# A change to a kernel

A Trainium2 kernel in raw Bass. Each change is traced through the code before it is run; then its result is given, and at the end why.

## The inputs

From the reference program:

~~~python
kernel_name = 'mk_conv_seq_d2_conv_nchw256_8c8d96'
~~~

The reference program's inputs, by name, type and shape:

~~~text
x: float32 [4, 256, 64, 64]
L0_conv_w1: float32 [128, 256, 7, 7]
L0_conv_b1: float32 [128]
L0_conv_w2: float32 [49, 128, 1, 1]
L0_conv_b2: float32 [49]
L1_conv_w1: float32 [64, 256, 1, 1]
L1_conv_g1: float32 [64]
L1_conv_b1: float32 [64]
L1_conv_w2: float32 [64, 64, 3, 3]
L1_conv_g2: float32 [64]
L1_conv_b2: float32 [64]
L1_conv_w3: float32 [256, 64, 1, 1]
L1_conv_g3: float32 [256]
L1_conv_b3: float32 [256]
~~~

## The kernel

This version passes the check below. Parts that the changes do not touch are left out, as marked.

~~~python
from contextlib import ExitStack
import numpy as np
import concourse.bass as bass
from concourse import mybir
F32 = mybir.dt.float32
F32R = mybir.dt.float32r
ALU = mybir.AluOpType
ACT = mybir.ActivationFunctionType
AX_X = mybir.AxisListType.X
P = 128
B, C, H, W = 4, 256, 64, 64
CB = C // P
K = 7
KK = K * K
KP = KK - 1
MID0 = 128
SH, SW = H // 2, W // 2
SPX = SH * SW
HALF = SPX // 2
HR = SH // 2
PAD = K // 2
NT = SH // 4
MID1 = 64
STEPS = 4 * B
EPS = 1e-5
PAIRS = 2 * B
XC = W + 2 * PAD + 2
XLEN = SH * XC + 6
NF = K * KP
BANK = 10 * KP
JN = SW // 4 + 1
SIG = 4 * JN * 16
TWO, ONE, MINUS, HALF1, MHALF, ZERO, INF = range(7)
TAPS = {TWO: (0, 1), ONE: (2, 3), MINUS: (4, 5), HALF1: (6, 7), MHALF: (8, 9), ZERO: (10, 11), INF: (12,)}
NW = 13
DIRECT = {0: 10, 3: 12, 4: 11}
PART, WHOLE = 0, 1
SUMS = {3: [(PART, 0, 4.0, 2, 0), (PART, 1, 4.0, 3, 1), (WHOLE, 0, 2.0, 1, 0),
# ... lines 39 to 43 left out
WHOLES = [t[1] for v in (3, 6) for t in SUMS[v] if t[0] == WHOLE]
MADE = {3: len(SUMS[3]), 6: len(SUMS[3]) + len(SUMS[6])}
WHOLE_AT = [n + 1 for n, t in enumerate(SUMS[3] + SUMS[6]) if t[0] == WHOLE]
ORDER = [(TWO, 0), (ONE, 0), (MINUS, 0), (TWO, 1), (ONE, 1), (MINUS, 1), (HALF1, 0), (MHALF, 0), (HALF1, 1), (MHALF, 1),
         (ZERO, 0), (INF, 0), (ZERO, 1), (INF, 1)]
BANKS = {TWO: 0, ONE: 1, MINUS: 2, HALF1: 1, MHALF: 2, ZERO: 0, INF: 1}
CHUNKS = len(ORDER)
NCHUNK = PAIRS * CHUNKS
RING = 5
XBUFS = 3
XT_SLOTS = 6
TBUFS = 2
SLOTS = CHUNKS // 2
LAG = 3
DRAIN = STEPS - LAG
PXB = 12 * SW
TSTRIDE = PXB + 4
PXSTRIDE = 2 * NT * TSTRIDE - 4
BANDS = P * (PXSTRIDE + 4)
WIN = 10
def window(h, t):
    return max(4 * t - PAD, HR * h), min(4 * t + 4 + PAD, HR * h + HR)
TILES = [[t for t in range(NT) if window(h, t)[0] < window(h, t)[1]] for h in range(2)]
UNITS = [(h, t) for h in range(2) for t in TILES[h]]
def chunk_of(k):
    s, c = divmod(k, CHUNKS)
    return s, ORDER[c][0], ORDER[c][1]
def chunk_at(s, point, cb):
    return CHUNKS * s + ORDER.index((point, cb))
BY_POOL = (ONE, MINUS)
def signals(k):
    mine = chunk_of(k)[1] in BY_POOL
    return sum((chunk_of(i)[1] in BY_POOL) == mine for i in range(k + 1))
(C_ONE, C_SUM, C_DIFF, C_TWO), C_HALF, C_MHALF, C_ZERO, C_INF, COMBOS = range(4), 7, 11, 15, 16, 17
def build(nc, x, w1, b1, w2, b2, v1, g1, c1, v2, g2, c2, v3, g3, c3, out):
    bands = nc.dram_tensor("bands", (2 * BANDS,), F32, kind="Internal").ap()
    x1_dram = nc.dram_tensor("x1_dram", (STEPS, CB, P, SPX), F32, kind="Internal").ap()
    y1_dram = nc.dram_tensor("y1_dram", (STEPS, MID1, SPX), F32, kind="Internal").ap()
    top = ExitStack()
    with top:
        def sem(name):
            return top.enter_context(nc.semaphore(name))
        def sb(stack, name, shape, dt=F32):
            return stack.enter_context(nc.sbuf_tensor(name, shape, dt))
        ps = top.enter_context(nc.psum_tensor("ps", [P, 8, 512], F32))
        psR = [ps[:, 3, :], ps[:, 4, :]]
        psXT, psB, psU = ps[:, 5, :], ps[:, 6, :], ps[:, 7, :]
        psW = [ps[:, 3, :], ps[:, 4, :], ps[:, 7, :], ps[:, 6, :]]
# ... lines 92 to 148 left out
        y = sb(l1, "y", [P, 8, SPX])
        v3_hi = sb(l1, "v3_hi", [P, 2, C], F32R)
        v3_lo = sb(l1, "v3_lo", [P, 2, C], F32R)
        stats = sb(l1, "stats", [P, 16, 6])
        sums = sb(l1, "sums", [P, 8])
# ... lines 154 to 174 left out
        vraw.close()
        vT = sb(h1s, "vT", [P, C])
        cov = sb(h1s, "cov", [P, P])
        quad = sb(h1s, "quad", [P, C])
        rest = sb(h1s, "rest", [P, 2 * MID1 * 9 - 2 * C - P])
        v2_hi = sb(h1s, "v2_hi", [P, 6, P], F32R)
        v2_lo = sb(h1s, "v2_lo", [P, 6, P], F32R)
        h1s.close()
        h2_hi = sb(l1, "h2_hi", [P, 8, SPX], F32R)
# ... lines 184 to 187 left out
        def x1_place(u):
            return y[:, 4:8, :] if u == 6 else x1in[:, (2, 3, 4, 5, 6, 1, None, 0)[u], :, :]
        def out_place(u):
            place = x1_place(u - 1) if u else y[:, 0:4, :]
            return place.rearrange("p i e -> p (i e)").rearrange("p (r c) -> p r c", c=W)
# ... lines 193 to 216 left out
        v_loaded = sem("v_loaded")
        y_loaded, borders, corners, vt_done, v_hi_done, v_lo_done = sem("y_loaded"), sem("borders"), sem("corners"), sem("vt_done"), sem("v_hi_done"), sem("v_lo_done")
        bn_dve, bn_pe, bn_act = sem("bn_dve"), sem("bn_pe"), sem("bn_act")
        relu1, h1_hi_done, h1_lo_done = sem("relu1"), sem("h1_hi_done"), sem("h1_lo_done")
        relu2, h2_lo_done = sem("relu2"), sem("h2_lo_done")
        c2_done, c2_copied, c2_stat = sem("c2_done"), sem("c2_copied"), sem("c2_stat")
        vT_done, center_done, cov_zero, centered = sem("vT_done"), sem("center_done"), sem("cov_zero"), sem("centered")
        hT_ps, hT_hi_done, hT_lo_done, gram_done = sem("hT_ps"), sem("hT_hi_done"), sem("hT_lo_done"), sem("gram_done")
        quad_ps, sums_ps = sem("quad_ps"), sem("sums_ps")
# ... lines 226 to 229 left out
        def schedule(q):
            conv = q // 2 if q < 2 * PAIRS else None
            first = SLOTS * q
            image = q - LAG if 0 <= q - LAG < STEPS else None
            tail = q - LAG - 1 if 0 <= q - LAG - 1 < STEPS else None
            coming = q - LAG + 1 if 0 <= q - LAG + 1 < STEPS else None
            soft = q // 2 - 1 if q % 2 == 0 and 0 <= q // 2 - 1 < PAIRS else None
            return conv, first, image, tail, coming, soft
        def image_parts(q, part):
            if q == 2 * PAIRS - 1:
                return tuple(range(SLOTS, 2 * SLOTS + 1)) if part == 2 * SLOTS else (part // 2,) if part % 2 else ()
            return (part,)
        def positions(flat, off, step):
            return bass.AP(tensor=flat.tensor, offset=flat.offset + off,
                           ap=[list(flat.ap[0]), [step, 4 * JN], [4 * JN * step, 8], [1, 2]])
        def packed(flat):
            return flat.rearrange("p (m g b) -> p m g b", g=8, b=2)
        def every_fourth(flat, t):
            return flat[:, 2 * t:2 * t + 8 * SH * JN - 6].rearrange("p (m b) -> p m b", b=2)[:, ::4, :]
        def xflat(i):
            return xbuf[:, i % XBUFS, :]
        def made(eng, k):
            eng.wait_ge(sig_pool if chunk_of(k)[1] in BY_POOL else sig_dve, signals(k))
        def split(k, i):
            return packed(ring[:, k % RING, i, :])
        def comb(s, i):
            return COMBOS * s + i + 1
        def last_unit(t):
            return max(i for i, (h, tt) in enumerate(UNITS) if tt == t)
        def band_cols(t):
            return (P if t == 0 else SW), (2 * P if t == NT - 1 else 3 * P - SW)
        def band_rows(t):
            lo, hi = band_cols(t)
            return slice((lo - SW) // SW, (hi - SW) // SW)
        def window_of(cols):
            return cols.rearrange("p (r f j) -> p r j f", f=4, j=8)
        def by_fours(tile):
            return tile.rearrange("p r (j f) -> p r j f", f=4)
# ... lines 268 to 277 left out
        def band_at(g, t):
            if g >= DRAIN:
                return band2_hi[:, t, :, :], band2_lo[:, t, :, :]
            return band_hi[:, t % 4, :, :], band_lo[:, t % 4, :, :]
        def xT_pair(g, pt):
            if g >= DRAIN:
                return xT2_hi[:, 2 * pt:2 * pt + 2, :], xT2_lo[:, 2 * pt:2 * pt + 2, :]
            at = (NT * g + 2 * pt) % XT_SLOTS
            return xT_hi[:, at:at + 2, :], xT_lo[:, at:at + 2, :]
# ... lines 287 to 296 left out
        def hT_bank(k):
            return ps[:, (0, 1, 4, 5)[k % 4], :]
        def f_banks(m):
            at = (0, 4, 6, 2)[m % 4]
            return ps[:, at:at + 2, :]
        def late(g, h):
            return 2 * g + h >= 2 * DRAIN - 1
        def raw_of(g, t):
            if g == STEPS - 1:
                return raw2[:, t, :] if t < 4 else raw[:, t - 4, :]
            return raw[:, t, :]
        def second(g, h):
            return g >= DRAIN - 1 and h == 1
        def psX(g, h):
            return [ps[:, 0, :], ps[:, 1, :]] if second(g, h) else [ps[:, 3, :], ps[:, 4, :]]
        def x1_of(g, h):
            return (x1_2, x1_2_hi, x1_2_lo) if second(g, h) else (x1, x1_hi, x1_lo)
        def y1_of(g):
            return y1_2 if g >= DRAIN and g % 2 else y1
        def before_half(g, h):
            if g >= DRAIN:
                return 2 * g + h - 1
            return None if second(g, h) else 2 * g + h
        turns = []
        def take(kind, g, i):
            late = [t for t in turns if t[4]]
            now = (kind, g, i) == ("proj", DRAIN - 1, 1) or g >= DRAIN
            turns.append((kind, g, i, (2, 5, 6, 7)[len(late) % 4] if now else 5 + len(turns) % 3, now))
        for q in range(2 * PAIRS):
            conv, first, image, tail, coming, soft = schedule(q)
            for kind, of, i in (("band", image, 0), ("x", image, 0), ("band", image, 1), ("band", image, 2),
                                ("proj", tail, 1), ("x", image, 1), ("band", image, 3), ("band", image, 4),
# ... lines 329 to 342 left out
        def turn_bank(kind, g, i):
            return ps[:, turns[turn_of[kind, g, i]][3], :]
# ... lines 345 to 359 left out
        def h1_part(h1, i, a):
            return h1[64 * a:64 * a + 64, i // 2, i % 2, a:a + SH, 1:SW + 1]
        def y_part(i, a):
            return y[64 * a:64 * a + 64, i, :].rearrange("p (r c) -> p r c", c=SW)
        def store_out(sp, u):
            n, cb = u // 2, u % 2
            for h in range(2):
                sp.wait_ge(f_out, 4 * u + 2 * h + 2)
                sp.dma_start(out[n, cb * P:(cb + 1) * P, 32 * h:32 * h + 32, :],
                             out_place(u)[:, 32 * h:32 * h + 32, :]).then_inc(out_stored, 16)
        def v2_of(rows, ty):
            at = (ty % 2) * 3 * MID1
            return psR[ty // 2][rows, at:at + 3 * MID1].rearrange("p (t m) -> p t m", m=MID1)
        def v2_blocks(v):
            even, odd = slice(0, MID1), slice(MID1, P)
            return [(v[even, 0:3, even], 1), (v[even, 0:3, odd], 0), (v[even, 3:6, odd], 2),
                    (v[odd, 0:3, even], 0), (v[odd, 3:6, even], 2), (v[odd, 3:6, odd], 1)]
        @block.sync
        def _(sp):
# ... lines 379 to 413 left out
            sp.wait_ge(bands_zero, 64)
            def load_xq(g, pt):
                if g > DRAIN:
                    sp.wait_ge(chunk_done, NCHUNK)
                elif pt >= 2:
                    sp.wait_ge(xt_done, 4 * g + pt - 1)
                elif g:
                    sp.wait_ge(xt_done, 4 * (g - 1) + pt + 3)
                else:
                    sp.wait_ge(chunk_done, 1)
                n, a = g // 4, (g // 2) % 2
                for cb in range(CB):
                    src = x[n, cb * P:(cb + 1) * P].rearrange("p (r a) w -> p r a w", a=2)[:, 8 * pt:8 * pt + 8, a, :]
                    if g > DRAIN:
                        sp.dma_start(xq2[:, pt, cb, :, :], src).then_inc(xq2_loaded[pt], 16)
                    else:
                        sp.dma_start(xq[:, pt % 2, cb, :, :], src).then_inc(xq_loaded[pt % 2], 16)
            def spill(s, first):
                sp.wait_ge(comb_done, comb(s, C_ZERO - 1 if first == 1 else C_INF))
                if s:
                    sp.wait_ge(add_done, 2 * s)
                cols = slice(1, 3) if first == 1 else slice(0, 4, 3)
                sp.dma_start(up[0:P - 2, cols, :], logit[2:P, cols, 0:3 * KP]).then_inc(spilled, 16)
                sp.dma_start(dn[2:P, cols, :], logit[0:P - 2, cols, BANK - 3 * KP:BANK]).then_inc(spilled, 16)
            def scatter(s):
                sp.wait_ge(probs_done, s + 1)
                for h in range(2):
                    if s > 1:
                        sp.wait_ge(raw_loaded[h], 16 * 2 * (s - 1))
                n = (K - 1) * SW + K
                for row in range(4):
                    dst = bass.AP(tensor=bands.tensor, offset=BANDS * (s % 2) + 32 * row * PXSTRIDE + (row + 1) * SW - PAD,
                                  ap=[[TSTRIDE, P], [8 * PXSTRIDE + 1, 4], [1, n]])
                    sp.dma_start(dst, wide[:, :, row, 0:n]).then_inc(scattered, 16)
            def load_raw(g, h):
                sp.wait_ge(scattered, 64 * (g // 2 + 1))
                if g == STEPS - 1:
                    sp.wait_ge(chunk_done, NCHUNK)
                    if h == 1:
                        sp.wait_ge(bt_done, NT * (g - 1) + 5)
                    place = raw2[:, :, :] if h == 0 else raw[:, 0:4, :]
                else:
                    if g:
                        sp.wait_ge(bt_done, NT * (g - 1) + (5 if h == 0 else NT))
                    else:
                        sp.wait_ge(chunk_done, 1)
                    place = raw[:, 4 * h:4 * h + 4, :]
                src = bass.AP(tensor=bands.tensor, offset=BANDS * (g // 2 % 2) + (8 * h + g % 2) * TSTRIDE,
                              ap=[[PXSTRIDE, P], [2 * TSTRIDE, 4], [1, PXB]])
                sp.dma_start(place, src).then_inc(raw2_loaded if g == STEPS - 1 and h == 0 else raw_loaded[h], 16)
            def store_y(g):
                sp.wait_ge(y1_done, 2 * g + 2)
                n, a, b = g // 4, (g // 2) % 2, g % 2
                if g >= STEPS - LAG:
                    sp.dma_start(y[64 * a:64 * a + 64, 2 * n + b, :], y1_of(g)[:, :, :].rearrange("m h e -> m (h e)")).then_inc(y1_stored[g % 2], 16)
                else:
                    sp.dma_start(y1_dram[g], y1[:, :, :].rearrange("m h e -> m (h e)")).then_inc(y1_stored[g % 2], 16)
            def load_y(i):
                n, a, b = i // 4, (i // 2) % 2, i % 2
                sp.wait_ge(y1_stored[i % 2], 16 * (i // 2 + 1))
                sp.dma_start(y[64 * a:64 * a + 64, 2 * n + b, :], y1_dram[i]).then_inc(y_loaded, 16)
            def half(q):
                conv, first, image, tail, coming, soft = schedule(q)
                if soft is not None:
                    spill(soft, 0)
                if image is not None:
                    load_xq(image, 2)
                if q % 2 == 1 and conv is not None:
                    load_x(2 * conv + XBUFS)
                if tail is not None:
                    store_y(tail)
                if image is not None:
                    load_xq(image, 3)
                if soft is not None:
                    scatter(soft)
                if q % 2 == 1 and conv is not None:
                    load_x(2 * conv + 1 + XBUFS)
                    spill(conv, 1)
                    if q == 2 * PAIRS - 1:
                        spill(conv, 0)
                if coming is not None:
                    load_xq(coming, 0)
                    load_raw(coming, 0)
                if q == 2 * PAIRS - 1:
                    for pt in range(2):
                        load_xq(DRAIN + 1, pt)
                if coming is not None:
                    load_xq(coming, 1)
                    load_raw(coming, 1)
                if q == 2 * PAIRS - 1:
                    scatter(conv)
            def load_v():
                sp.wait_ge(chunk_done, NCHUNK)
                sp.wait_ge(comb_done, COMBOS * PAIRS)
                for g in range(2):
                    sp.dma_start(v3raw[:, :, g, :], v3.rearrange("(b p) m x y -> p b (m x y)", p=P)).then_inc(v_loaded, 16)
                    sp.dma_start(v2raw[0:MID1, g, :], v2.rearrange("o i y x -> o (i y x)")).then_inc(v_loaded, 16)
            for q in range(2 * PAIRS):
                half(q)
            for pt in (2, 3):
                load_xq(DRAIN, pt)
            for pt in (2, 3):
                load_xq(DRAIN + 1, pt)
            for h in range(2):
                load_raw(DRAIN + 1, h)
            for h in range(2):
                load_raw(DRAIN + 2, h)
            load_v()
            store_y(DRAIN - 1)
            store_y(DRAIN)
            for i in range(4):
                load_y(i)
            store_y(DRAIN + 1)
            for i in range(4, STEPS - LAG):
                load_y(i)
            store_y(DRAIN + 2)
            for h in range(2):
                sp.wait_ge(x1_stored[h], 16 * STEPS)
            def load_x1(u):
                n, cb = u // 2, u % 2
                sp.dma_start(x1_place(u), x1_dram[4 * n:4 * n + 4, cb].rearrange("s p e -> p s e")).then_inc(x1_back[u], 16)
            sp.wait_ge(y1_stat, 2 * STEPS)
            for h in range(2):
                sp.wait_ge(y1_stored[h], 16 * STEPS // 2)
            for u in range(5):
                load_x1(u)
            sp.wait_ge(c2_done, 16)
            load_x1(5)
            sp.wait_ge(hT_ps, 16)
            sp.wait_ge(h2_lo_done, 8)
            load_x1(6)
            sp.wait_ge(sums_ps, 1)
            sp.wait_ge(bn_dve, BN3_READ)
            load_x1(7)
            for u in range(8):
                store_out(sp, u)
            sp.wait_ge(out_stored, 16 * 16)
        @block.gpsimd
        def _(pool):
# ... lines 553 to 579 left out
            def sig_lo(k):
                pool.wait_ge(sig_hi_done, k + 1)
                pool.tensor_tensor(split(k, 1), positions(whole[:, k % TBUFS, :], 0, 2), split(k, 0).bitcast(F32), ALU.subtract
                                   ).then_inc(sig_lo_done, 1)
# ... lines 584 to 599 left out
            def filter_lo(i):
                cb, j = divmod(i, len(WHOLES))
                pool.wait_ge(wsum_hi_done, i + 1)
                w = WHOLES[j]
                pool.tensor_tensor(w_lo[:, cb, w, :], wsum[:, i % 3, :], w_hi[:, cb, w, :].bitcast(F32), ALU.subtract
                                   ).then_inc(wsum_lo_done, 1)
# ... lines 606 to 631 left out
            pool.wait_ge(sig_lo_done, NCHUNK)
            for t in (v2_hi, v2_lo, v3_hi, v3_lo):
                pool.memset(t[:, :, :].bitcast(F32), 0.0).then_inc(corners, 1)
            pool.wait_ge(corners, 4)
# ... lines 636 to 659 left out
        def _(act):
            def copy(dst, src):
                return act.activation(dst, src, ACT.Copy)
            act.wait_ge(prep_pe, 3)
            for kb in range(CB):
                copy(v1pack[:, kb, 0:MID1], psXT[:, kb * MID1:(kb + 1) * MID1]).then_inc(v1_hi_done, 1)
            act.wait_ge(consts, 11)
            def sig_hi(k):
                made(act, k)
                if k >= RING:
                    act.wait_ge(chunk_done, k - RING + 1)
                copy(split(k, 0), positions(whole[:, k % TBUFS, :], 0, 2)).then_inc(sig_hi_done, 1)
            def whole_hi(i):
                cb, j = divmod(i, len(WHOLES))
                act.wait_ge(wmade, MADE[6] * cb + WHOLE_AT[j])
                copy(w_hi[:, cb, WHOLES[j], :], wsum[:, i % 3, :]).then_inc(wsum_hi_done, 1)
            for i in range(CB * K):
                cb, v = divmod(i, K)
                act.wait_ge(weff_done, i + 1)
                if v in DIRECT:
                    copy(w_hi[:, cb, DIRECT[v], :], psW[i % 4][:, 0:NF]).then_inc(whi_done, 1)
                if cb:
                    act.wait_ge(wmade, MADE[3] if v <= 3 else MADE[6])
                copy(wf[:, v, :], psW[i % 4][:, 0:NF]).then_inc(wf_done, 1)
                if 1 <= i <= RING - 3:
                    sig_hi(i - 1)
# ... lines 686 to 695 left out
            def x_hi(g, h):
                act.wait_ge(unit_done, len(UNITS) * g + (5 if h == 0 else 10))
                if before_half(g, h):
                    act.wait_ge(y_done, before_half(g, h))
                for cb in range(CB):
                    copy(x1_of(g, h)[1][:, cb, :], psX(g, h)[cb]).then_inc(x1_hi_done, 1)
            def x_out(g, h):
                if g >= DRAIN:
                    act.wait_ge(x1_stored[h], 16 * g)
                elif h == 1 and g < DRAIN - 1:
                    act.wait_ge(x1_stored[0], 16 * (g + 1))
                elif h == 0 and g:
                    act.wait_ge(x1_stored[1], 16 * g)
                for cb in range(CB):
                    if late(g, h):
                        act.wait_ge(x1_lo_done, 4 * g + 2 * h + cb + 1)
                    copy(x1_of(g, h)[0][:, cb, :], psX(g, h)[cb]).then_inc(x1_done, 1)
                act.wait_ge(x1_done, 4 * g + 2 * h + 2)
                act.dma_start(x1_dram[g][:, :, h * HALF:(h + 1) * HALF].rearrange("b p e -> p b e"),
                              x1_of(g, h)[0][:, :, :]).then_inc(x1_stored[h], 16)
            def xT(g, pt):
                act.wait_ge(xt_done, 4 * g + pt + 1)
                wait_xT(act, g, pt)
                copy(xT_pair(g, pt)[0], turn_bank("x", g, pt).rearrange("p (t c) -> p t c", c=C)).then_inc(xT_hi_done, 1)
            def bandhi(g, t):
                act.wait_ge(bt_done, NT * g + t + 1)
                wait_slot(act, g, t)
                lo, hi = band_cols(t)
                copy(by_fours(band_at(g, t)[0][:, band_rows(t), :]), window_of(turn_bank("band", g, t)[:, lo:hi])).then_inc(band_hi_done, 1)
            def yhalf(g, h):
                act.wait_ge(y_done, 2 * g + h + 1)
                if g > DRAIN:
                    act.wait_ge(y1_stored[g % 2], 16 * (g // 2))
                elif 0 < g < DRAIN:
                    act.wait_ge(y1_stored[(g - 1) % 2], 16 * ((g + 1) // 2))
                copy(y1_of(g)[:, h, :], turn_bank("proj", g, h)[MID1:P, :]).then_inc(yhalf_done, 1)
            def exponentials(s):
                act.wait_ge(sub_done, s + 1)
                act.activation(probs[:, :, :, 0], smx[:, 1, :].rearrange("p (w r) -> p w r", r=4), ACT.Exp, scale=-1.0).then_inc(exp_done, 1)
                act.activation(probs[:, :, :, 1:KK], probs[:, :, :, 1:KK], ACT.Exp).then_inc(exp_done, 1)
# ... lines 736 to 756 left out
            def half(q):
                conv, first, image, tail, coming, soft = schedule(q)
                for part in range(2 * SLOTS + 1):
                    if part == 0 and tail is not None:
                        x_hi(tail, 1)
                        x_out(tail, 1)
                    if part == 6 and tail is not None:
                        yhalf(tail, 1)
                    if image is not None:
                        for i in image_parts(q, part):
                            image_part(image, i)
                            if i == 11 and q == 2 * PAIRS - 1:
                                exponentials(PAIRS - 1)
                    if part == 6 and soft is not None:
                        exponentials(soft)
                    if part % 2 and conv is not None and 0 < first + part // 2 < NCHUNK - RING + 2:
                        sig_hi(first + part // 2 + RING - 2)
            def drain(g):
                x_hi(g - 1, 1)
                for t in range(NT):
                    if t % 2 == 0:
                        xT(g, t // 2)
                    if t == 2:
                        x_out(g - 1, 1)
                    if t == 3:
                        yhalf(g - 1, 1)
                    if t == 7:
                        x_hi(g, 0)
                    bandhi(g, t)
                x_out(g, 0)
                yhalf(g, 0)
            def prepare(parts):
                act.wait_ge(corners, 4)
                act.wait_ge(vt_done, 2)
                for a in parts:
                    rows = slice(64 * a, 64 * a + 64)
                    for dst, ty in v2_blocks(v2_hi)[3 * a:3 * a + 3]:
                        copy(dst, v2_of(rows, ty)).then_inc(v_hi_done, 1)
                    copy(v3_hi[rows, a, :], psR[1][rows, C:2 * C]).then_inc(v_hi_done, 1)
            for q in range(2 * PAIRS):
                half(q)
            for g in range(DRAIN, STEPS):
                drain(g)
            x_hi(STEPS - 1, 1)
            prepare((0,))
            yhalf(STEPS - 1, 1)
            x_out(STEPS - 1, 1)
            prepare((1,))
            copy(vT[:, :], psR[1][:, C:2 * C]).then_inc(vT_done, 1)
            def root(i, k):
                act.wait_ge(bn_dve, k)
                act.activation(mv[:, 8:10], mv[:, 6:8], ACT.Sqrt).then_inc(bn_act, 1)
            root(1, BN1_ROOT)
            act.wait_ge(bn_dve, BN1_END)
            act.wait_ge(y_loaded, 16 * (STEPS - LAG))
            act.wait_ge(unit_done, len(UNITS) * STEPS)
            for i in range(8):
                if i == 6:
                    for h in range(2):
                        act.wait_ge(y1_stored[h], 16 * STEPS // 2)
                act.activation(y[:, i, :], y[:, i, :], ACT.Relu, bias=shift[:, 0:1], scale=scale[:, 0:1]).then_inc(relu1, 1)
                act.wait_ge(relu1, i + 1)
                for a in range(2):
                    copy(h1_part(h1_hi, i, a), y_part(i, a)).then_inc(h1_hi_done, 1)
            act.wait_ge(h1_lo_done, 16)
            for k in range(16):
                act.wait_ge(c2_done, k + 1)
                copy(y[:, k // 2, (k % 2) * HALF:(k % 2 + 1) * HALF], ps[:, k % 8, :]).then_inc(c2_copied, 1)
            def hT_hi(k):
                act.wait_ge(hT_ps, k + 1)
                if k >= 2:
                    act.wait_ge(gram_done, k - 1)
                copy(hT[:, k % 2, :, 0:P], hT_bank(k).rearrange("p (t c) -> p t c", c=P)).then_inc(hT_hi_done, 1)
            root(2, BN2_ROOT)
            act.wait_ge(bn_dve, BN2_END)
            for i in range(8):
                if i == 0:
                    act.wait_ge(c2_copied, 16)
                act.activation(y[:, i, :], y[:, i, :], ACT.Relu, bias=shift[:, 1:2], scale=scale[:, 1:2],
                               accum_out=sums[:, i:i + 1]).then_inc(relu2, 1)
                if i:
                    for k in (2 * i - 2, 2 * i - 1):
                        hT_hi(k)
            for k in (14, 15):
                hT_hi(k)
            root(3, BN3_ROOT)
# ... lines 843 to 857 left out
        def _(pe):
            def mm3(dst, l_hi, l_lo, r_hi_, r_lo_, first, last, **kw):
                pe.matmul(dst, l_hi, r_hi_, start=first, stop=False, **kw)
                pe.matmul(dst, l_hi, r_lo_, start=False, stop=False, **kw)
                return pe.matmul(dst, l_lo, r_hi_, start=False, stop=last, **kw)
# ... lines 863 to 885 left out
            def conv_part(k, part):
# ... lines 887 to 902 left out
                for q, rho in todo[:cut] if part == 0 else todo[cut:]:
                    at = 16 * (JN * rho + q)
                    hi, lo = (ring[:, k % RING, i, at:at + P] for i in range(2))
                    w = taps[q]
                    mm = mm3(ps[:, BANKS[point], KP * rho:KP * rho + NF], hi, lo, w_hi[:, cb, w, :], w_lo[:, cb, w, :],
                             (cb, q, rho) == (0, 0, 0), (cb, q, rho) == (CB - 1, len(taps) - 1, 3), skip_group_check=True)
                if part == 1:
# ... lines 910 to 936 left out
            def unit(g, i):
# ... lines 938 to 945 left out
                pe.wait_ge(xT_lo_done, 4 * g + t // 2 + 1)
                lo, hi = window(h, t)
                win = slice(lo - (4 * t - PAD), hi - (4 * t - PAD))
                xs, bands_of = xT_pair(g, t // 2), band_at(g, t)
                for cb in range(CB):
                    cols = slice(cb * P, (cb + 1) * P)
                    mm = mm3(psX(g, h)[cb][:, (lo - HR * h) * SW:(hi - HR * h) * SW],
                             xs[0][:, t % 2, cols], xs[1][:, t % 2, cols], bands_of[0][:, win, :], bands_of[1][:, win, :],
                             first, t == TILES[h][-1], skip_group_check=True)
# ... lines 955 to 996 left out
            def half(q):
                conv, first, image, tail, coming, soft = schedule(q)
                for part in range(2 * SLOTS + 1):
                    if part == 5 and tail is not None:
                        proj(tail, 1)
                    if image is not None:
                        for i in image_parts(q, part):
                            image_part(image, i)
                    if conv is not None and part < 2 * SLOTS:
                        conv_part(first + part // 2, part % 2)
            def drain(g):
                for t in range(NT):
                    if t % 2 == 0:
                        x_T(g, t // 2)
                    if t == 2:
                        proj(g - 1, 1)
                    band_T(g, t)
                    if t >= 2:
                        unit(g, t - 2)
                unit(g, 6)
                proj(g, 0)
                for i in (7, 8, 9):
                    unit(g, i)
            def prepare():
                pe.wait_ge(v_loaded, 16 * 4)
                pe.wait_ge(x1_lo_done, 4 * STEPS - 2)
                pe.wait_ge(x1_done, 4 * STEPS - 2)
                for k in range(2):
                    for t in range(6 - 3 * k):
                        mm = pe.transpose(psR[k][:, t * MID1:(t + 1) * MID1], v2raw[0:MID1, :, 6 * k + t::9],
                                          ident[0:MID1, 0:MID1])
                    if k == 1:
                        for cb in range(CB):
                            mm = pe.transpose(psR[1][:, C + cb * P:C + (cb + 1) * P], v3raw[:, cb, :, :], ident[:, :])
                    mm.then_inc(vt_done, 1)
            for q in range(2 * PAIRS):
                half(q)
            for g in range(DRAIN, STEPS):
                drain(g)
            prepare()
            proj(STEPS - 1, 1)
            def average(k, col):
                pe.wait_ge(bn_dve, k)
                pe.matmul(ps[:, 7, 0:1], gavg[:, :], mv[:, col:col + 1], start=True, stop=True).then_inc(bn_pe, 1)
            pe.wait_ge(bn_dve, BN1_STAT)
            pe.matmul(ps[:, 7, 0:2], gavg[0:MID1, :], mv[0:MID1, 0:2], start=True, stop=True).then_inc(bn_pe, 1)
            pe.wait_ge(v_lo_done, 8)
            pe.wait_ge(v_hi_done, 8)
            pe.wait_ge(vT_done, 1)
            pe.wait_ge(borders, 8)
            for k in range(16):
                n1, b, h = k // 4, (k // 2) % 2, k % 2
                if k >= 8:
                    pe.wait_ge(c2_copied, k - 7)
                taps = sorted(range(6), key=lambda t: (b + t % 3 - 1) % 2)
                for i, t in enumerate(taps):
                    xb = b + t % 3 - 1
                    if k % 4 == 0:
                        pe.wait_ge(h1_lo_done, 4 * n1 + 2 * (xb % 2) + 2)
                    r0, c0 = HR * h + t // 3, 1 + xb // 2
                    src = n1, xb % 2, slice(r0, r0 + HR), slice(c0, c0 + SW)
                    mm = mm3(ps[:, k % 8, :], v2_hi[:, t, :], v2_lo[:, t, :],
                             h1_hi[:, src[0], src[1], src[2], src[3]], h1_lo[:, src[0], src[1], src[2], src[3]],
                             i == 0, i == 5)
                mm.then_inc(c2_done, 1)
            def warm(count):
                for i in range(count):
                    pe.matmul(ps[:, 3, :], v2_hi[:, 0, :], v2_hi[:, 0:4, :].rearrange("p t m -> p (t m)"), start=True, stop=True)
            pe.wait_ge(c2_copied, 12)
            warm(10)
            average(BN2_MEAN, 0)
            average(BN2_VAR, 4)
            warm(16)
            def hT_of(k):
                i, h = divmod(k, 2)
                pe.wait_ge(centered, 2 * i + 2)
                if k >= 4:
                    pe.wait_ge(hT_lo_done, k - 3)
                for t in range(4):
                    at = h * HALF + t * P
                    mm = pe.transpose(hT_bank(k)[:, t * P:(t + 1) * P], y[:, i, at:at + P], ident[:, :])
                mm.then_inc(hT_ps, 1)
            def gram(k):
                pe.wait_ge(hT_hi_done, k + 1)
                pe.wait_ge(hT_lo_done, k + 1)
                for t in range(4):
                    mm = pe.matmul(ps[:, 2, 0:2 * P], hT[:, k % 2, t, 0:P], hT[:, k % 2, t, :], start=(k, t) == (0, 0), stop=(k, t) == (15, 3))
                mm.then_inc(gram_done, 1)
            for k in range(16):
                hT_of(k)
                if k >= 2:
                    gram(k - 2)
            gram(14)
            gram(15)
            def last(m):
                u, h, a = m // 4, (m // 2) % 2, m % 2
                n, cb = u // 2, u % 2
                if m == 3:
                    pe.wait_ge(bn_dve, BN3_READ)
                elif m >= 4:
                    pe.wait_ge(f_added, m - 3)
                for b in range(2):
                    sub = 2 * n + b
                    pe.wait_ge(centered, 2 * sub + 2)
                    pe.wait_ge(h2_lo_done, sub + 1)
                    mm = mm3(f_banks(m)[:, b, :], v3_hi[:, a, cb * P:(cb + 1) * P], v3_lo[:, a, cb * P:(cb + 1) * P],
                             h2_hi[:, sub, h * HALF:(h + 1) * HALF], h2_lo[:, sub, h * HALF:(h + 1) * HALF], True, True)
                mm.then_inc(f_done, 1)
            last(0)
            pe.wait_ge(bn_dve, BN3_COV)
            pe.wait_ge(vT_done, 1)
            pe.matmul(ps[:, 3, 0:C], cov[:, :], vT[:, :], start=True, stop=True).then_inc(quad_ps, 1)
            last(1)
            pe.wait_ge(bn_dve, BN3_QUAD)
            for cb in range(CB):
                pe.matmul(ps[:, 3, C + 2 * cb:C + 2 * cb + 2], vT[:, cb * P:(cb + 1) * P], gm[:, 0:2], start=True, stop=True)
                mm = pe.matmul(ps[:, 3, C + 4 + cb:C + 5 + cb], quad[:, cb * P:(cb + 1) * P], gm[:, 15:16], start=True, stop=True)
            mm.then_inc(sums_ps, 1)
            for m in range(2, 32):
                last(m)
        @block.vector
        def _(dve):
            def minus(dst, a, b):
                return dve.tensor_tensor(dst, a, b, ALU.subtract)
            dve.wait_ge(consts, 11)
            dve.wait_ge(masked, 4)
            for i, cols in enumerate((ident[:, 14::16], ident[:, 0::16], ident[:, 0:16], ident[:, P - 16:P],
                                      ident[:, 15::16], ident[:, 1::16])):
                dve.tensor_reduce(edge[:, i:i + 1], cols, AX_X, ALU.add).then_inc(edge_done, 1)
            dve.wait_ge(edge_done, 6)
            dve.tensor_tensor(edge[:, 0:2], edge[:, 0:2], edge[:, 4:6], ALU.add).then_inc(edge_done, 1)
            dve.wait_ge(edge_done, 7)
            dve.tensor_scalar(edge[:, 0:4], edge[:, 0:4], -1.0, 1.0, ALU.mult, ALU.add).then_inc(edge_done, 1)
            dve.wait_ge(edge_done, 8)
            for f in range(4):
                if f < PAD:
                    dve.tensor_copy(inside[:, f, 0:PAD - f], edge[:, 2:3].to_broadcast([P, PAD - f])).then_inc(edge_done, 1)
                if f:
                    dve.tensor_copy(inside[:, f, K - f:K], edge[:, 3:4].to_broadcast([P, f])).then_inc(edge_done, 1)
            dve.wait_ge(edge_done, 14)
            dve.wait_ge(small_loaded, 64)
            dve.tensor_copy(b1bc[:, :], b1s[:, 0:1].to_broadcast([P, P])).then_inc(prep_dve, 1)
            dve.wait_ge(prep_pe, 1)
            minus(b2row[:, :], b2raw[:, 1:KK], b2raw[:, 0:1].to_broadcast([1, KP])).then_inc(prep_dve, 1)
            dve.tensor_copy(edge[:, 6:7], psU[:, 0:1]).then_inc(edge_done, 1)
            dve.wait_ge(edge_done, 15)
            minus(w2T[:, :], psU[:, 1:KK], edge[:, 6:7].to_broadcast([P, KP])).then_inc(prep_dve, 1)
            dve.wait_ge(v1_hi_done, 2)
            for kb in range(CB):
                minus(v1pack[:, kb, MID1:P], psXT[:, kb * MID1:(kb + 1) * MID1],
                      v1pack[:, kb, 0:MID1].bitcast(F32)).then_inc(v1_lo_done, 1)
            dve.wait_ge(prep_pe, 4)
# ... lines 1149 to 1151 left out
            def filter_op(out, factor, a, b):
                if counted[0]:
                    dve.wait_ge(wmade, counted[0])
                dve.scalar_tensor_tensor(out=out, in0=a, scalar=factor, in1=b, op0=ALU.mult, op1=ALU.add).then_inc(wmade, 1)
                counted[0] += 1
# ... lines 1157 to 1175 left out
                def make(factor, a, b, done):
                    dve.scalar_tensor_tensor(out=dst, in0=a, scalar=factor, in1=b, op0=ALU.mult, op1=ALU.add).then_inc(done, 1)
# ... lines 1178 to 1188 left out
            def a_of(i):
                s, cb = divmod(i, 2)
                dve.wait_ge(sig_dve, signals(chunk_at(s, TWO, cb)))
                n = 2 * (SH * XC // 2 + 2)
                flat = xflat(i)
                dve.scalar_tensor_tensor(out=flat[:, 0:n], in0=flat[:, 0:n], scalar=-2.0, in1=flat[:, 2:n + 2],
                                         op0=ALU.mult, op1=ALU.add).then_inc(a_done, 1)
            def b_of(i):
                dve.wait_ge(a_done, i + 1)
                if i:
                    dve.wait_ge(sig_pool, signals(chunk_at((i - 1) // 2, MINUS, (i - 1) % 2)))
                a, b = (xflat(i)[:, o:o + SH * XC].rearrange("p (m c) -> p m c", c=8)[:, :, 0:4] for o in (2, 6))
                dve.scalar_tensor_tensor(out=pairs2.rearrange("p (m c) -> p m c", c=4), in0=a, scalar=-0.25, in1=b,
                                         op0=ALU.mult, op1=ALU.add).then_inc(b_done, 1)
            def signal_slot(k):
                if k + RING - 1 < NCHUNK:
                    signal(k + RING - 1)
            for i in range(CB * K):
                cb, v = divmod(i, K)
                if v in DIRECT:
                    w = DIRECT[v]
                    dve.wait_ge(whi_done, len(DIRECT) * cb + sorted(DIRECT).index(v) + 1)
                    dve.wait_ge(wf_done, i + 1)
                    minus(w_lo[:, cb, w, :], psW[i % 4][:, 0:NF], w_hi[:, cb, w, :].bitcast(F32)).then_inc(wlo_done, 1)
                if v in (3, 6):
                    filters(cb, v)
# ... lines 1215 to 1222 left out
            def bank(i):
                return ps[:, i, 0:BANK]
# ... lines 1225 to 1246 left out
            def softmax_top(s):
# ... lines 1248 to 1262 left out
                dve.wait_ge(max_done, 2 * s + 2)
                minus(probs[:, :, :, 1:KK], lg, m.unsqueeze(3).to_broadcast([P, 4, 4, KP])).then_inc(sub_done, 1)
            def softmax_end(s):
                dve.wait_ge(exp_done, 2 * s + 2)
# ... lines 1267 to 1281 left out
            def x_lo(g, h):
                for cb in range(CB):
                    dve.wait_ge(x1_hi_done if late(g, h) else x1_done, 4 * g + 2 * h + cb + 1)
                    if cb == 0 and before_half(g, h):
                        dve.wait_ge(y_done, before_half(g, h))
                    minus(x1_of(g, h)[2][:, cb, :], psX(g, h)[cb], x1_of(g, h)[1][:, cb, :].bitcast(F32)).then_inc(x1_lo_done, 1)
            def xT(g, pt):
                dve.wait_ge(xT_hi_done, 4 * g + pt + 1)
                wait_xT(dve, g, pt)
                hi, lo = xT_pair(g, pt)
                minus(lo, turn_bank("x", g, pt).rearrange("p (t c) -> p t c", c=C), hi.bitcast(F32)).then_inc(xT_lo_done, 1)
            def bandlo(g, t):
                dve.wait_ge(band_hi_done, NT * g + t + 1)
                wait_slot(dve, g, t)
                lo, hi = band_cols(t)
                at = band_at(g, t)
                minus(by_fours(at[1][:, band_rows(t), :]), window_of(turn_bank("band", g, t)[:, lo:hi]),
                      by_fours(at[0][:, band_rows(t), :].bitcast(F32))).then_inc(band_lo_done, 1)
            def y_out(g, h):
                dve.wait_ge(yhalf_done, 2 * g + h + 1)
                dve.tensor_tensor(y1_of(g)[:, h, :], turn_bank("proj", g, h)[0:MID1, :], y1_of(g)[:, h, :], ALU.add).then_inc(y1_done, 1)
                dve.wait_ge(y1_done, 2 * g + h + 1)
                dve.bn_stats(stats1[:, 2 * g + h, :], y1_of(g)[:, h, :]).then_inc(y1_stat, 1)
# ... lines 1305 to 1318 left out
            def half(q):
                conv, first, image, tail, coming, soft = schedule(q)
                combos = ({10: (C_ONE,), 12: (C_SUM, C_DIFF)} if q % 2 == 0 else
                          {0: (C_TWO, C_TWO + 1), 2: (C_TWO + 2, C_TWO + 3), 4: (C_HALF, C_HALF + 1, C_HALF + 2), 6: (C_HALF + 3,),
                           8: (C_MHALF, C_MHALF + 1), 10: (C_MHALF + 2, C_MHALF + 3), 12: (C_ZERO,)})
                for part in range(2 * SLOTS + 1):
                    if part == 0 and soft is not None:
                        combine(soft, C_INF)
                    if part in (0, 7) and tail is not None:
                        y_out(tail, part // 7)
                    if part == 2 * SLOTS and q == 2 * PAIRS - 1:
                        combine(conv, C_INF)
                    if image is not None:
                        for i in image_parts(q, part):
                            image_part(image, i)
                            if i in (9, 12) and q == 2 * PAIRS - 1:
                                (softmax_top if i == 9 else softmax_end)(conv)
                    if part == 2 and tail is not None:
                        x_lo(tail, 1)
                    if conv is not None:
                        for i in combos.get(part, ()):
                            combine(conv, i)
                    if part == 4 and soft is not None:
                        softmax_top(soft)
                    if part == 7 and soft is not None:
                        softmax_end(soft)
                    if conv is not None and part < 2 * SLOTS:
                        if part % 2:
                            signal_slot(first + part // 2)
                        if q % 2 == 1 and conv + 1 < PAIRS and part in (7, 9):
                            (a_of if part == 7 else b_of)(2 * conv + 2)
                        if q % 2 == 1 and conv + 1 < PAIRS and part == 13:
                            a_of(2 * conv + 3)
                        if q % 2 == 0 and conv and part == 1:
                            b_of(2 * conv + 1)
            def drain(g):
                y_out(g - 1, 0)
                x_lo(g - 1, 1)
                for t in range(NT):
                    if t % 2 == 0:
                        xT(g, t // 2)
                    if t == 3:
                        y_out(g - 1, 1)
                    if t == 7:
                        x_lo(g, 0)
                    bandlo(g, t)
            def prepare():
                dve.wait_ge(v_hi_done, 8)
                dve.wait_ge(vT_done, 1)
                for a in range(2):
                    rows = slice(64 * a, 64 * a + 64)
                    for k in range(3 * a, 3 * a + 3):
                        (lo, ty), (hi, _) = v2_blocks(v2_lo)[k], v2_blocks(v2_hi)[k]
                        minus(lo, v2_of(rows, ty), hi.bitcast(F32)).then_inc(v_lo_done, 1)
                    minus(v3_lo[rows, a, :], psR[1][rows, C:2 * C], v3_hi[rows, a, :].bitcast(F32)).then_inc(v_lo_done, 1)
            for q in range(2 * PAIRS):
                half(q)
            for g in range(DRAIN, STEPS):
                drain(g)
            y_out(STEPS - 1, 0)
            x_lo(STEPS - 1, 1)
            y_out(STEPS - 1, 1)
            done = [0]
            def link(op):
                done[0] += 1
                op.then_inc(bn_dve, 1)
                dve.wait_ge(bn_dve, done[0])
            def hT_lo(k):
                dve.wait_ge(hT_hi_done, k + 1)
                if k >= 2:
                    dve.wait_ge(gram_done, k - 1)
                minus(hT[:, k % 2, :, P:2 * P], hT_bank(k).rearrange("p (t c) -> p t c", c=P), hT[:, k % 2, :, 0:P].bitcast(F32)
                      ).then_inc(hT_lo_done, 1)
            def affine(i, width, var, mean, gamma, beta, roots):
                link(dve.tensor_scalar(mv[:, 6:8], var, EPS, None, ALU.add))
                dve.wait_ge(bn_act, roots)
                sc, sh = scale[:, i:i + width], shift[:, i:i + width]
                link(dve.reciprocal(mv[:, 10:12], mv[:, 8:10]))
                link(dve.tensor_tensor(sc, mv[:, 10:10 + width], gamma, ALU.mult))
                link(dve.tensor_tensor(mv[:, 12:12 + width], mean, sc, ALU.mult))
                link(dve.tensor_tensor(sh, beta, mv[:, 12:12 + width], ALU.subtract))
            def norm(i, pes):
                link(dve.bn_aggr(mv[:, 0:2], stats[:, :, :].rearrange("p k e -> p (k e)")))
                dve.wait_ge(bn_pe, pes)
                link(dve.tensor_copy(mv[:, 2:3], ps[:, 7, 0:1]))
                link(dve.tensor_tensor(mv[:, 3:4], mv[:, 0:1], mv[:, 2:3], ALU.subtract))
                link(dve.scalar_tensor_tensor(out=mv[:, 4:5], in0=mv[:, 3:4], scalar=mv[:, 3:4], in1=mv[:, 1:2],
                                              op0=ALU.mult, op1=ALU.add))
                dve.wait_ge(bn_pe, pes + 1)
                link(dve.tensor_copy(mv[:, 5:6], ps[:, 7, 0:1]))
                affine(i, 1, mv[:, 5:6].to_broadcast([P, 2]), mv[:, 2:3], bn[:, 2 * i:2 * i + 1],
                       bn[:, 2 * i + 1:2 * i + 2], i + 1)
            dve.wait_ge(bn_loaded, 16 * 12)
            dve.tensor_scalar(gm[:, 2:3], bn[:, 3:4], 0.0, None, ALU.max).then_inc(center_done, 1)
            dve.memset(gm[:, 15:16], 1.0 / (B * H * W)).then_inc(center_done, 1)
            dve.wait_ge(y1_stat, 2 * STEPS)
            link(dve.bn_aggr(mv[0:MID1, 0:2], stats1[:, :, :].rearrange("p k e -> p (k e)")))
            dve.wait_ge(bn_pe, 1)
            link(dve.tensor_scalar(mv[:, 2:4], ps[:, 7, 0:2], 2.0, None, ALU.mult))
            affine(0, 1, mv[:, 3:4].to_broadcast([P, 2]), mv[:, 2:3], bn[:, 0:1], bn[:, 1:2], 1)
            prepare()
            dve.wait_ge(x1_stored[0], 16 * STEPS)
            dve.wait_ge(x1_stored[1], 16 * STEPS)
            dve.wait_ge(y1_stored[1], 16 * STEPS // 2)
            for i in range(8):
                for a in range(2):
                    dve.wait_ge(h1_hi_done, 2 * i + a + 1)
                    minus(h1_part(h1_lo, i, a), y_part(i, a), h1_part(h1_hi, i, a).bitcast(F32)).then_inc(h1_lo_done, 1)
            for k in range(16):
                dve.wait_ge(c2_copied, k + 1)
                dve.bn_stats(stats[:, k, :], y[:, k // 2, (k % 2) * HALF:(k % 2 + 1) * HALF]).then_inc(c2_stat, 1)
            dve.wait_ge(c2_stat, 16)
            norm(1, 2)
            dve.wait_ge(center_done, 2)
            for i in range(8):
                dve.wait_ge(relu2, i + 1)
                dve.tensor_scalar(y[:, i, :], y[:, i, :], gm[:, 2:3], None, ALU.subtract).then_inc(centered, 1)
                dve.wait_ge(centered, 2 * i + 1)
                dve.tensor_copy(h2_hi[:, i, :], y[:, i, :]).then_inc(centered, 1)
                if i:
                    for k in (2 * i - 2, 2 * i - 1):
                        hT_lo(k)
            link(dve.tensor_reduce(gm[:, 3:4], sums[:, :], AX_X, ALU.add))
            link(dve.tensor_scalar(gm[:, 14:15], gm[:, 3:4], 2.0 / (B * H * W), gm[:, 2:3], ALU.mult, ALU.subtract))
            link(dve.tensor_scalar(gm[:, 0:2], gm[:, 14:15].to_broadcast([P, 2]), 0.5, None, ALU.mult))
            for k in (14, 15):
                hT_lo(k)
            dve.wait_ge(cov_zero, 1)
            dve.wait_ge(gram_done, 16)
            for a in range(2):
                rows = slice(64 * a, 64 * a + 64)
                link(dve.tensor_copy(cov[rows, 64 * a:64 * a + 64], ps[rows, 2, 64 * a:64 * a + 64]))
            for a in range(2):
                rows, cols = slice(64 * a, 64 * a + 64), slice(64 * a, 64 * a + 64)
                part = cov[rows, cols]
                link(dve.scalar_tensor_tensor(out=part, in0=ps[rows, 2, P + 64 * a:P + 64 * a + 64], scalar=2.0, in1=part,
                                              op0=ALU.mult, op1=ALU.add))
            dve.wait_ge(quad_ps, 1)
            link(dve.tensor_tensor(quad[:, :], ps[:, 3, 0:C], vT[:, :], ALU.mult))
            dve.wait_ge(sums_ps, 1)
            link(dve.tensor_copy(gm[:, 4:10], ps[:, 3, C:C + 6]))
# ... lines 1460 to 1474 left out
_INS = ["x", "L0_conv_w1", "L0_conv_b1", "L0_conv_w2", "L0_conv_b2", "L1_conv_w1", "L1_conv_g1", "L1_conv_b1",
        "L1_conv_w2", "L1_conv_g2", "L1_conv_b2", "L1_conv_w3", "L1_conv_g3", "L1_conv_b3"]
def kernel(**inputs):
# ... lines 1478 to 1481 left out
    for name in _INS:
        a = np.ascontiguousarray(inputs[name])
        arrays[f"in_{name}"] = a
        args.append(nc.dram_tensor(f"in_{name}", a.shape, mybir.dt.from_np(a.dtype), kind="ExternalInput").ap())
    args.append(nc.dram_tensor("out_0", (B, C, H, W), F32, kind="ExternalOutput").ap())
# ... lines 1487 to 1490 left out
~~~

## The check

Each version is built for the chip and then run in the instruction-level simulator with its race detector on. The run must end, and the outputs must be finite and agree with the reference within bounds. A version can fail by a data race, a semaphore race, a deadlock, NaN or inf, wrong values, a read of memory that it has not written, or a refusal by the build. The simulator fills memory that was never written with NaN and refuses most reads of bytes that still belong to an earlier tile. The race detector takes semaphore waits and drains, with what follows from them, as order. Queue order serves between TensorE's matmuls and transposes, except in the row-tile case below; on another engine it does not order a compute instruction's write after an earlier compute instruction's read, whatever the distance. It also counts as data races, when nothing orders them, two engines on one PSUM bank and 32-partition quadrant, reads included; two matmuls from different row tiles of one tiling mode into one bank and quadrant; and two Pool instructions in which different Q7 cores both read or both write the same 16 partitions, the cores being counted from each operand's start partition. A wait on an engine's compute instruction covers its earlier compute instructions. Most reads of SBUF or PSUM bytes last written under another tensor's name are refused, padding included.

## Change 1, to the kernel above

~~~diff
--- before.py
+++ after.py
@@ -501,6 +501,7 @@
                     load_xq(coming, 1)
                     load_raw(coming, 1)
                 if q == 2 * PAIRS - 1:
+                    load_xq(coming, 2)
                     scatter(conv)
             def load_v():
                 sp.wait_ge(chunk_done, NCHUNK)
@@ -510,8 +511,7 @@
                     sp.dma_start(v2raw[0:MID1, g, :], v2.rearrange("o i y x -> o (i y x)")).then_inc(v_loaded, 16)
             for q in range(2 * PAIRS):
                 half(q)
-            for pt in (2, 3):
-                load_xq(DRAIN, pt)
+            load_xq(DRAIN, 3)
             for pt in (2, 3):
                 load_xq(DRAIN + 1, pt)
             for h in range(2):
@@ -793,6 +793,7 @@
                     for dst, ty in v2_blocks(v2_hi)[3 * a:3 * a + 3]:
                         copy(dst, v2_of(rows, ty)).then_inc(v_hi_done, 1)
                     copy(v3_hi[rows, a, :], psR[1][rows, C:2 * C]).then_inc(v_hi_done, 1)
+                    copy(vT[rows, :], psR[1][rows, C:2 * C]).then_inc(vT_done, 1)
             for q in range(2 * PAIRS):
                 half(q)
             for g in range(DRAIN, STEPS):
@@ -802,7 +803,6 @@
             yhalf(STEPS - 1, 1)
             x_out(STEPS - 1, 1)
             prepare((1,))
-            copy(vT[:, :], psR[1][:, C:2 * C]).then_inc(vT_done, 1)
             def root(i, k):
                 act.wait_ge(bn_dve, k)
                 act.activation(mv[:, 8:10], mv[:, 6:8], ACT.Sqrt).then_inc(bn_act, 1)
@@ -1042,7 +1042,7 @@
             pe.matmul(ps[:, 7, 0:2], gavg[0:MID1, :], mv[0:MID1, 0:2], start=True, stop=True).then_inc(bn_pe, 1)
             pe.wait_ge(v_lo_done, 8)
             pe.wait_ge(v_hi_done, 8)
-            pe.wait_ge(vT_done, 1)
+            pe.wait_ge(vT_done, 2)
             pe.wait_ge(borders, 8)
             for k in range(16):
                 n1, b, h = k // 4, (k // 2) % 2, k % 2
@@ -1104,7 +1104,7 @@
                 mm.then_inc(f_done, 1)
             last(0)
             pe.wait_ge(bn_dve, BN3_COV)
-            pe.wait_ge(vT_done, 1)
+            pe.wait_ge(vT_done, 2)
             pe.matmul(ps[:, 3, 0:C], cov[:, :], vT[:, :], start=True, stop=True).then_inc(quad_ps, 1)
             last(1)
             pe.wait_ge(bn_dve, BN3_QUAD)
@@ -1362,21 +1362,21 @@
                     if t == 7:
                         x_lo(g, 0)
                     bandlo(g, t)
-            def prepare():
-                dve.wait_ge(v_hi_done, 8)
-                dve.wait_ge(vT_done, 1)
-                for a in range(2):
-                    rows = slice(64 * a, 64 * a + 64)
-                    for k in range(3 * a, 3 * a + 3):
-                        (lo, ty), (hi, _) = v2_blocks(v2_lo)[k], v2_blocks(v2_hi)[k]
-                        minus(lo, v2_of(rows, ty), hi.bitcast(F32)).then_inc(v_lo_done, 1)
-                    minus(v3_lo[rows, a, :], psR[1][rows, C:2 * C], v3_hi[rows, a, :].bitcast(F32)).then_inc(v_lo_done, 1)
+            def prepare(a):
+                dve.wait_ge(v_hi_done, 4 * a + 4)
+                dve.wait_ge(vT_done, a + 1)
+                rows = slice(64 * a, 64 * a + 64)
+                for k in range(3 * a, 3 * a + 3):
+                    (lo, ty), (hi, _) = v2_blocks(v2_lo)[k], v2_blocks(v2_hi)[k]
+                    minus(lo, v2_of(rows, ty), hi.bitcast(F32)).then_inc(v_lo_done, 1)
+                minus(v3_lo[rows, a, :], psR[1][rows, C:2 * C], v3_hi[rows, a, :].bitcast(F32)).then_inc(v_lo_done, 1)
             for q in range(2 * PAIRS):
                 half(q)
             for g in range(DRAIN, STEPS):
                 drain(g)
             y_out(STEPS - 1, 0)
             x_lo(STEPS - 1, 1)
+            prepare(0)
             y_out(STEPS - 1, 1)
             done = [0]
             def link(op):
@@ -1416,7 +1416,7 @@
             dve.wait_ge(bn_pe, 1)
             link(dve.tensor_scalar(mv[:, 2:4], ps[:, 7, 0:2], 2.0, None, ALU.mult))
             affine(0, 1, mv[:, 3:4].to_broadcast([P, 2]), mv[:, 2:3], bn[:, 0:1], bn[:, 1:2], 1)
-            prepare()
+            prepare(1)
             dve.wait_ge(x1_stored[0], 16 * STEPS)
             dve.wait_ge(x1_stored[1], 16 * STEPS)
             dve.wait_ge(y1_stored[1], 16 * STEPS // 2)
~~~

### Trace

1. The hunks, in order.
 - SP `half`: at q=15, `load_xq(coming, 2)` is issued before `scatter(conv)`. It touches `xq[:, 0]`, `xq_loaded[0]` and a wait on `xt_done`.
 - SP after the loop: only `load_xq(DRAIN, 3)` remains of the pair.
 - ACT `prepare`: a half-copy `vT[rows, :]` from `psR[1][rows, C:2 * C]` (bank 4) is added per `a`, incrementing `vT_done`.
 - ACT: the full `vT` copy is removed.
 - PE: two waits on `vT_done` go from 1 to 2.
 - DVE: `prepare` takes `a`. `prepare(0)` runs before `y_out(STEPS - 1, 1)`, and `prepare(1)` stands at the old place. `v2_lo`, `v3_lo`, banks 3 and 4, `v_hi_done`, `vT_done` and `v_lo_done` are touched.

2. Constants: PAIRS=8, STEPS=16, LAG=3, DRAIN=13, NT=8. At q=15, conv=7, image=12, tail=11, coming=13, soft=None. So `load_xq(coming, 2)` is `load_xq(13, 2)`, the same load as the removed one. It takes the branch `elif pt >= 2`: `xt_done >= 4*13+2-1 = 53`, which is the end of `x_T(13, 0)`.

3. Does placing that wait before `scatter(7)` make a cycle? `x_T(13, 0)` is the first call of PE `drain(13)`, after `half(15)`.
 - Its input is `load_xq(13, 0)`, issued earlier in SP `half(15)` behind `xt_done >= 4*12+0+3 = 51`, the end of `x_T(12, 2)`.
 - Image 12's own loads `(12, 2)` and `(12, 3)` come still earlier in the same `half`.
 - `load_xq(14, 0)` and `load_xq(14, 1)` wait for `chunk_done` NCHUNK, reached in PE `half(15)`; `load_xq(13, 1)` waits for 52, reached with image 12.
 So SP arrives at the new wait without needing anything behind it, as far as its own commands go.

4. Could PE, ACT or DVE need `scatter(7)` before `x_T(13, 0)`? `scatter(7)` writes the band buffer read by `load_raw(g)` with `g // 2 == 7`, that is g=14 and 15. Those loads, behind `scattered >= 64*8`, stand after the loop. Images 12 and 13 use `scatter(6)`, issued at q=14. `load_raw(13, 0)` and `load_raw(13, 1)` precede the new wait.
 Bank reuse before `x_T(13, 0)` also needs consumers in ACT and DVE. ACT's `exponentials(7)` and DVE's `softmax_top(7)` and `softmax_end(7)` sit inside `half(15)`; their data comes from `spill(7, 1)` and `spill(7, 0)`, already issued. `yhalf(12, 0)` needs `y1_stored[1] >= 96`, six odd stores through `store_y(11)`, and tail=11 is stored earlier in this `half`. The bodies of `softmax_end`, `x_T`, `take_bank` and `image_part` are left out or partly so; no printed line makes this path wait for `scatter(7)`. There is no visible cycle, only a later scatter.

5. Does the moved load overwrite live data or mix semaphore counts? The buffer is `xq[:, 0]`, last read by `x_T(13, 0)`, which the value 53 covers. The order on `xq_loaded[0]` stays (13,0), then (13,2), and the second is issued only after the first was consumed, so these two loads are not in flight together on the count. `load_xq(14, ...)` uses `xq2_loaded`. `load_xq(13, 3)` waits for 54, `x_T(13, 1)`, at t=2 of `drain(13)`; ahead of it in `drain(13)` stand `x_T(13, 0)` and `band_T(13, 0..1)`, the latter from loaded raw 13. This closes.

6. `scatter(7)` still waits for `raw_loaded[h] >= 16*2*6 = 192`. Loads through g=13 precede it on SP, as before the edit; `load_raw(13, 0)` waits for `bt_done >= 8*12+5`, by which image 12's transposes have consumed earlier data. The order of scatter and raw loads is unchanged.

7. Now `vT`. Who owns its bytes when rows 0 to 63 are written earlier? `vraw.close()` precedes `vT`, `cov`, `quad`, `rest`, whose widths sum to 256+128+256+512 = 1152 words, the size of `v2raw`'s row (2*576). So `vT` plausibly lies over the raw weights. The readers are the transposes in PE `prepare`. ACT `prepare` begins with `act.wait_ge(vt_done, 2)`, and the second increment is on the last transpose, after every read of `v2raw` and `v3raw`. The Trainium skill's page on TensorE states that matmuls start and complete in program order, so count 2 covers all. Those reads in turn follow `v_loaded`, whose DMA reused the bytes after convolution ended.
 Rows 64 to 127 are written at `prepare((1,))`, the old place. Together the halves cover all 128 rows before any `vT` reader.

8. Does the new ACT copy conflict on bank 4? `psR[1]` is `ps[:, 4, :]`. In that period ACT's `x_out(15, 1)` and DVE's `x_lo(15, 1)` use `psX(15, 1)`: `second` is true (15 >= 12, h=1), so banks 0 and 1. Late projections take banks from (2, 5, 6, 7). The PE transposes into banks 3 and 4 finished under `vt_done`. No other engine is in bank 4 rows 0 to 63 until DVE `prepare(0)`.

9. DVE `prepare(0)` waits for `v_hi_done >= 4` and `vT_done >= 1`. ACT `prepare((0,))` issues three `v2_blocks` copies and one `v3_hi` copy (counts 1 to 4), then the `vT` copy (count 1). Only ACT increments these, and its queue is strict FIFO per the skill's TensorE page. ACT's reads of rows 0 to 63 in banks 3 and 4 are therefore over.
 While DVE reads them, ACT may run `prepare((1,))`: rows 64 to 127 of the same banks. Is that a collision? The skill's PSUM page gives bank × 32-partition quadrant as the unit: quadrants 0 and 1 against 2 and 3. `v2_blocks[0:3]` are all `even` rows and `[3:6]` all `odd`, so neither side strays. No collision.

10. Are `v2_lo` and `v3_lo` ready for the earlier write? Pool memsets all four tensors and raises `corners`; ACT waits for `corners >= 4` before its first copy, and DVE follows through `v_hi_done`. The zeros outside the blocks precede the DVE write. The reads `hi.bitcast(F32)` are of the three blocks just counted, and `v3_hi[0:64, 0, :]` is count 4.

11. Can DVE `prepare(0)` deadlock before `y_out(15, 1)`? ACT order is `x_hi(15, 1)`, `prepare((0,))`, `yhalf(15, 1)`, `x_out(15, 1)`. `prepare((0,))` needs PE `prepare`, which waits for `x1_lo_done` and `x1_done` at 62, both from (15, 0) in `drain(15)`. `x_out(15, 1)` waits for `x1_lo_done` 63 and 64 from `x_lo(15, 1)`, which DVE issues before `prepare(0)`. Could `corners` depend on `y_out(15, 1)`? That operation needs `yhalf(15, 1)`, which ACT already issues only after the `corners` wait, so such a dependence would have hung the passing kernel. No cycle.

12. `prepare(1)` waits for 8 and 2. ACT's `prepare((1,))` raises them before `root(1)`, and `affine(0)` waits for `bn_act` from that root, so DVE's place is reachable. `v_lo_done` totals 4+4 = 8, matching PE's wait. PE's `vT_done >= 2` before conv2 guards bank 4 against ACT's last read, and `v_lo_done >= 8` guards it against DVE.
 No printed wait on `vT_done` keeps a stale value. Lines 636 to 659, 843 to 857 and 1460 to 1474 are left out and not guessed at.

13. Legality: the new copies are fp32 PSUM to SBUF on ACT, 64 partitions from start 0 or 64, with the same start on both sides. The DVE operations are the same instructions moved; each takes one PSUM input and one SBUF input. No allocation changes.

14. No fault was found. The riskiest new access is DVE's `prepare(0)` reading banks 3 and 4 beside ACT's `prepare((1,))`; it is closed by `dve.wait_ge(vT_done, a + 1)` and the split by rows into different quadrants. The next risk is SP's wait for 53 ahead of `scatter(7)`, closed by `load_raw` of images 14 and 15 being the scatter's only printed consumer. The forecast is a pass, with a small remainder for unseen waits.

Verdict before the run: it passes the check (chance of passing: 90 in 100).

### Result

The version passed the check.

## Why change 1 passed

A near version failed with a data race:

~~~text
PsumBankConflict: PSUM bank conflict (core 0): Activation READ(ps) and the earlier DVE READ(ps) both use PSUM bank 4, partitions 0-31, and nothing orders them: the earlier instruction is DVE instruction #723 and engine Activation is only synchronized with DVE instructions through #719.
Prior Instruction I-11132 : DVE TensorTensor out=[dt.float32r@v3_lo_set:[[512, 64], [1, 256]]] in=[dt.float32@ps_set+2304:[[4096, 64], [1, 256]], dt.float32@v3_hi_set:[[512, 64], [1, 256]]] op=AluOpType.subtract  update:S[v_lo_done]++1
[cut]
~~~

From that version to this one:

~~~diff
--- before.py
+++ after.py
@@ -794,4 +794,5 @@
                         copy(dst, v2_of(rows, ty)).then_inc(v_hi_done, 1)
                     copy(v3_hi[rows, a, :], psR[1][rows, C:2 * C]).then_inc(v_hi_done, 1)
+                    copy(vT[rows, :], psR[1][rows, C:2 * C]).then_inc(vT_done, 1)
             for q in range(2 * PAIRS):
                 half(q)
@@ -803,5 +804,4 @@
             x_out(STEPS - 1, 1)
             prepare((1,))
-            copy(vT[:, :], psR[1][:, C:2 * C]).then_inc(vT_done, 1)
             def root(i, k):
                 act.wait_ge(bn_dve, k)
@@ -1043,5 +1043,5 @@
             pe.wait_ge(v_lo_done, 8)
             pe.wait_ge(v_hi_done, 8)
-            pe.wait_ge(vT_done, 1)
+            pe.wait_ge(vT_done, 2)
             pe.wait_ge(borders, 8)
             for k in range(16):
@@ -1105,5 +1105,5 @@
             last(0)
             pe.wait_ge(bn_dve, BN3_COV)
-            pe.wait_ge(vT_done, 1)
+            pe.wait_ge(vT_done, 2)
             pe.matmul(ps[:, 3, 0:C], cov[:, :], vT[:, :], start=True, stop=True).then_inc(quad_ps, 1)
             last(1)
@@ -1365,4 +1365,5 @@
             def prepare(a):
                 dve.wait_ge(v_hi_done, 4 * a + 4)
+                dve.wait_ge(vT_done, a + 1)
                 rows = slice(64 * a, 64 * a + 64)
                 for k in range(3 * a, 3 * a + 3):
~~~

The weakest place is PSUM bank 4, `psR[1]`. DVE `prepare(0)` now reads its partitions 0-63 while ACT may still be working on the same raw transposes. Two lines keep it right. `copy(vT[rows, :], psR[1][rows, C:2 * C])` confines each ACT read to one half, and `dve.wait_ge(vT_done, a + 1)` holds DVE until ACT has finished that half. ACT's later `prepare((1,))` touches only partitions 64-127, which are other quadrants.

The near version kept one full copy, `copy(vT[:, :], psR[1][:, C:2 * C])`, after `prepare((1,))`, and its DVE `prepare(a)` waited only for `v_hi_done`. The message names the DVE subtract into `v3_lo` over 64 partitions, and an Activation read of bank 4, partitions 0-31, ordered with DVE only through #719 when #723 was the reader. The Activation instruction is cut off; in the printed code, that full `vT` copy is the only ACT read of bank 4, partitions 0-31, after `prepare((0,))` and before the conv2 results.

The deciding rule, that two engines' unordered accesses to one bank and quadrant conflict even when both read, is in the message and in the Trainium skill's PSUM page. In the kernel before the change, `dve.wait_ge(vT_done, 1)` ahead of the whole `prepare()` protected the reads.

On a chip. No chip run of this version is shown, and a pass in the simulator leaves that open.

The trace in hindsight. The forecast was right. Step 9 decided it: counts 4 and 1 release DVE for partitions 0-63, and the `odd` blocks keep ACT's second half in other quadrants. Recounted: 53 for `load_xq(13, 2)`, 192 for `scatter(7)`, 96 for `yhalf(12, 0)`, 62 for PE `prepare`, and 1152 words in step 7 all agree with the code. Step 7's overlay of `vT` on `v2raw` is a guess from matching widths. Steps 4 and 12 rested partly on left-out lines. The pass settles, for the simulator, the doubt about the `scatter(7)` delay and a hang through `corners`.

To carry over. When a consumer of a PSUM bank is split by partition halves and moved earlier, check every other engine's read of that bank, including late full-height copies, for a wait on the same half or a different quadrant.
